# A change to a kernel

A Trainium2 kernel in raw Bass. Each change is traced through the code before it is run; then its result is given, and at the end why.

## The inputs

The reference program's inputs, by name, type and shape:

~~~text
L0_attn_x: float32 [16, 512, 128]
L0_attn_Wq: float32 [128, 128]
L0_attn_bq: float32 [128]
L0_attn_Wk: float32 [128, 128]
L0_attn_bk: float32 [128]
L0_attn_Wv: float32 [128, 128]
L0_attn_bv: float32 [128]
L0_attn_Wp: float32 [128, 128]
L0_attn_bp: float32 [128]
L0_attn_resolve_level: float32 []
L0_ffn_w_gate: int32 [384, 128]
L0_ffn_w_up: int32 [384, 128]
L0_ffn_w_down: int32 [128, 384]
L1_attn_ab: float32 [256, 64]
L1_attn_h_0: float32 [128]
L1_ffn_router_w: float32 [8, 128]
L1_ffn_w1: float32 [8, 512, 128]
L1_ffn_b1: float32 [8, 512]
L1_ffn_w2: float32 [8, 128, 512]
L1_ffn_b2: float32 [8, 128]
~~~

## The kernel

This version passes the check below. Parts that the changes do not touch are left out, as marked.

~~~python
import numpy as np
import concourse.bass as bass
from concourse import mybir
from contextlib import ExitStack
FP32 = mybir.dt.float32
FP32R = mybir.dt.float32r
INT32 = mybir.dt.int32
ALU = mybir.AluOpType
ACT = mybir.ActivationFunctionType
AX = mybir.AxisListType
B, T, C = 16, 512, 128
TT = T // 128
EPS = 1e-5
H, HD = 16, 8
HG = 4
NG = H // HG
GR = HG * HD
VW = 32
VG = HG * VW + 2
FFN = 384
FC = FFN // 128
STEPS = NG * TT
HALF = STEPS // 2
AHEAD = 12
FILL = 384
WAKE = 14
class Resident:
    def __init__(self, nc, ctx):
        self.x = ctx.enter_context(nc.sbuf_tensor("x_all", [128, B * TT, C], FP32))
        self.xn = ctx.enter_context(nc.sbuf_tensor("xn_all", [128, B * TT, C], FP32))
        self.ident = ctx.enter_context(nc.sbuf_tensor("ident", [128, 128], FP32))
def apart(eng, passed):
    eng.sem_inc(passed, 1)
def value_frame():
    f = np.zeros((128, NG, VG), np.float32)
    for i in range(HG):
        f[:, 0::2, VW * i + 1] = 1
        f[:, 1::2, VW * i + 15] = 1
    return f
def layer0(nc, res, dram, load_early):
    with ExitStack() as ctx:
        def sb(name, shape, dt=FP32):
            return ctx.enter_context(nc.sbuf_tensor(name, shape, dt))
        def sem(name):
            return ctx.enter_context(nc.semaphore(name))
# ... lines 46 to 76 left out
        def ps(name, shape):
            return ctx.enter_context(nc.psum_tensor(name, shape, FP32))
# ... lines 79 to 87 left out
        xn_ready = [sem("xn_ready"), sem("xn_out_ready")]
        side_ready, side_free = sem("side_ready"), sem("side_free")
        hi_ready, lo_ready, tanh_ready, h_ready = sem("hi_ready"), sem("lo_ready"), sem("tanh_ready"), sem("h_ready")
        parts_stored = sem("parts_stored")
# ... lines 92 to 100 left out
        def wait(eng, s, v):
            if not isinstance(v, int) or v > 0:
                eng.wait_ge(s, v)
        def h_before(b, f):
            return FC * b + {0: 0, 1: 2 - FC, 2: 1}[f]
        def exps(b, s, i):
            return HG * (STEPS * b + s) + i + 1
        def max_pairs(b, s, u):
            return 2 * (STEPS * b + s + AHEAD) + u + 1
        def qk_landed(b, p):
            return 2 * 16 * ((b - p) // 2 + 1) if isinstance(b, int) else 2 * 8 * (b - p) + 2 * 16
        SIDE = ["v", "g0", "u0", "g1", "u1", "max1", "g2", "u2", "xnT", "proj", "q", "k", "max0", None, None, "down"]
        OF = {"xnT": 2, "q": 2, "k": 2, "proj": -1, "max1": 0}
        HEAD_SIDE = ["bias", "xnT", "q", "k", "v", "g0", "u0", "g1", "u1", "g2", "u2", "down", "max0", "xnT", "q", "k"]
        HEAD_FIRST = 4
        def of(what):
            return OF.get(what, 1)
        def has_side(b, s):
            what = SIDE[s]
            if what is None:
                return False
            return not isinstance(b, int) or 0 <= b + of(what) < B
        def side(b, s):
            if isinstance(b, int):
                return len(HEAD_SIDE) + sum(has_side(a, t) for a in range(b) for t in range(STEPS)) + sum(has_side(b, t) for t in range(s))
            full = sum(w is not None for w in SIDE)
            return side(1, 0) - full + full * b + sum(w is not None for w in SIDE[:s])
        def side_of(b, what):
            return side(b, SIDE.index(what))
        def k_made(b):
            if isinstance(b, int) and b < 2:
                return (HEAD_SIDE.index("k") if b == 0 else len(HEAD_SIDE) - 1) + 1
            return side_of(b - 2, "k") + 1
        def max_group(s):
            return s + AHEAD >= STEPS, (s + AHEAD) % STEPS // TT, s % TT
        def max_pair(u):
            return 2 - 2 * u
        def has_max(b, s):
            return not (isinstance(b, int) and b == B - 1 and max_group(s)[0])
        def bodies(one):
            one(0, 0)
            with nc.Fori(0, (B - 4) // 2, engines=bass.OrderedEngineSet([one.engine.engine]), hint_back_edge=True) as n:
                one(2 * n + 1, 1)
                one(2 * n + 2, 0)
            for b in range(B - 3, B):
                one(b, b % 2)
        def tiles(b):
            return slice(TT * b, TT * b + TT) if isinstance(b, int) else bass.ds(TT * b, TT)
        def tile(b, t):
            return slice(TT * b + t, TT * b + t + 1) if isinstance(b, int) else bass.ds(TT * b + t, 1)
        def is_first(b):
            return isinstance(b, int) and b == 0
        def exists(b):
            return not isinstance(b, int) or b < B
        LOADS = 16 * (7 + 1 + 3 + 2)
        block = ctx.enter_context(nc.Block())
        @block.sync
        def _(sp):
# ... lines 159 to 171 left out
            def store_parts(b):
                for n, (parts, twice, once, hi, lo) in enumerate((("q_parts", slice(0, 3, 2), 1, q_hi, q_lo), ("k_parts", slice(0, 2), 2, k_hi, k_lo))):
                    sp.wait_ge(hi_ready, 2 * b + n + 1)
                    apart(sp, sp_passed)
                    sp.dma_start(dram[parts][:, twice, :], hi[:, None, :].bitcast(FP32).broadcast_to([C, 2, T])).then_inc(parts_stored, 16)
                    sp.wait_ge(lo_ready, 2 * b + n + 1)
                    apart(sp, sp_passed)
                    sp.dma_start(dram[parts][:, once, :], lo[:, :].bitcast(FP32)).then_inc(parts_stored, 16)
            def load_operands(b, p):
                sp.wait_ge(parts_stored, 4 * 16 * (b + 1) + 32)
                apart(sp, sp_passed)
                for op, parts in ((q_op, "q_parts"), (k_op, "k_parts")):
                    sp.dma_start(op[p][:, :, :].bitcast(FP32), dram[parts].rearrange("(g r) a t -> (r a) g t", r=GR)).then_inc(qk_loaded[p], 16)
            def place_maxima(b, p, half):
                sp.wait_ge(max_rows_ready, 2 * b + half + 1)
                for gg in range(2):
                    sp.dma_start(q_op[p][3::16, 2 * half + gg, :].bitcast(FP32), max_rows[half][2 * HG * gg:2 * HG * gg + 2 * HG, :].bitcast(FP32))\
                        .then_inc(max_rows_loaded[half], 16)
            def move_y(b, half):
                sp.wait_ge(y_evacuated, 2 * b + half + 1)
                if half == 0:
                    wait(sp, yT_ready, b)
                sp.dma_start(dram["dens"][half, :, :, :].rearrange("g i t -> i g t"), y_raw[1::16, :]).then_inc(den_stored, 16)
                for gg in range(2):
                    g = 2 * half + gg
                    sp.dma_start(y_rows[GR * g:GR * g + GR, :], y_raw[2 * gg::4, :]).then_inc(y_moved, 16)
# ... lines 198 to 222 left out
            def one(b, par):
                if exists(b + 1):
                    if not is_first(b):
                        sp.wait_ge(exp_scores, exps(b - 1, STEPS - 1, HG - 1))
                        apart(sp, sp_passed)
                    load_operands(b + 1, 1 - par)
                if not is_first(b):
                    move_y(b - 1, 1)
                    spread_inverses(b - 1)
                place_maxima(b, par, 1)
                if is_first(b):
                    load_early(sp)
                move_y(b, 0)
# ... lines 236 to 246 left out
        def _(pool):
# ... lines 248 to 250 left out
            def xn_turned(b):
                if isinstance(b, int) and b < 2:
                    return HEAD_SIDE.index("xnT") + 1 if b == 0 else len(HEAD_SIDE) - HEAD_SIDE[::-1].index("xnT")
                return side_of(b - 2, "xnT") + 1
            def normalise(n, b, k):
                if k == 0 and not is_first(b):
                    pool.wait_ge(side_free, xn_turned(b - 1))
                    apart(pool, pool_passed)
                pool.wait_ge(var_ready[k], n + 1)
# ... lines 260 to 264 left out
                pool.wait_ge(centred_ready[k], n + 1)
                out = res.xn[:, tiles(b), :] if k else xn[:, :, :]
                pool.tensor_tensor(out, centred[k][:, :, :], rstd[k][:, :, :].broadcast_to([128, TT, C]), ALU.mult).then_inc(xn_ready[k], 1)
            def split(b):
                for n, (full, hi, lo) in enumerate(((q_full, q_hi, q_lo), (k_full, k_hi, k_lo))):
                    pool.wait_ge(side_free, k_made(b) - 1 + n)
                    apart(pool, pool_passed)
                    pool.wait_ge(parts_stored, 4 * 16 * b + 32)
                    apart(pool, pool_passed)
                    pool.tensor_copy(hi[:, :], full[:, :]).then_inc(hi_ready, 1)
                    pool.wait_ge(hi_ready, 2 * b + n + 1)
                    pool.tensor_tensor(lo[:, :], full[:, :], hi[:, :].bitcast(FP32), ALU.subtract).then_inc(lo_ready, 1)
            def hidden(b, f, ups):
                pool.wait_ge(side_free, ups)
                pool.tensor_tensor(hT[:, f, :], silu_g[f % 2][:, :], up[f % 2][:, :], ALU.mult).then_inc(h_ready, 1)
            def normalise_y(b):
                pool.wait_ge(y_moved, NG * 16 * (b + 1))
                apart(pool, pool_passed)
                pool.wait_ge(inverse_spread, 16 * (b + 1))
                pool.tensor_tensor(yT[:, :], y_rows[:, :], inverse[:, :], ALU.mult).then_inc(yT_ready, 1)
            def gate_out(b, par, projected):
                pool.wait_ge(side_free, projected)
                pool.tensor_tensor(s_out[:, :, :], s_out[:, :, :], bp_row[:, None, :].broadcast_to([128, TT, C]), ALU.add).then_inc(biased, 1)
                pool.wait_ge(biased, b + 1)
                pool.tensor_tensor(s_out[:, :, :], s_out[:, :, :], gate[par][:, :, :], ALU.mult).then_inc(gated, 1)
                pool.wait_ge(gated, b + 1)
                pool.tensor_tensor(res.x[:, tiles(b), :], s_out[:, :, :], res.x[:, tiles(b), :], ALU.add).then_inc(x1_ready, 1)
# ... lines 292 to 295 left out
            for f in range(FC):
                hidden(0, f, HEAD_SIDE.index(f"u{f}") + 1)
            split(1)
            def one(b, par):
                if exists(b + 2):
                    normalise(b + 2, b + 2, 0)
                if exists(b + 1):
                    hidden(b + 1, 0, side_of(b, "u0") + 1)
                    hidden(b + 1, 1, side_of(b, "u1") + 1)
                if not is_first(b):
                    normalise_y(b - 1)
                if exists(b + 1):
                    hidden(b + 1, 2, side_of(b, "u2") + 1)
                if not is_first(b):
                    gate_out(b - 1, 1 - par, side_of(b, "proj") + 1)
                if exists(b + 2):
                    split(b + 2)
                if not is_first(b):
                    normalise(b - 1, b - 1, 1)
            one.engine = pool
            bodies(one)
            normalise_y(B - 1)
            gate_out(B - 1, (B - 1) % 2, side(B - 1, STEPS) + 1)
            normalise(B - 1, B - 1, 1)
        @block.vector
        def _(dve):
            def norm_stats(n, b, k, ts):
                if 0 in ts:
                    wait(dve, xn_ready[k], n)
                for t in ts:
                    dve.bn_stats(stats[k][:, t, :], res.x[:, tile(b, t), :]).then_inc(norm_step[k], 1)
            def norm_moments(n, k):
                dve.wait_ge(norm_step[k], (TT + 1) * n + TT)
                apart(dve, stats_passed)
                for t in range(TT):
                    last = dve.bn_aggr(moments[k][:, t, :], stats[k][:, t, :])
                last.then_inc(norm_step[k], 1)
                dve.wait_ge(norm_step[k], (TT + 1) * n + TT + 1)
                dve.tensor_scalar(var_eps[k][:, :], moments[k][:, :, 1], EPS, None, ALU.add).then_inc(var_ready[k], 1)
            def maximum(u, count, group, t):
                head = HG * (group % 2) + max_pair(u)
                dve.wait_ge(max_scores, count)
                dve.tensor_reduce(row_max[group // 2][:, t, head:head + 2], ps_max[u][:, :, :], AX.X, ALU.max)\
                   .then_inc(max_done, 1)
            def maxima_parts(n, half, tiles_done, rows_made):
                dve.wait_ge(max_done, tiles_done)
                wait(dve, side_ready, rows_made)
                dve.tensor_copy(max_parts[:, :, :, 0], row_max[half][:, :, :]).then_inc(max_hi_ready, 1)
                dve.wait_ge(max_hi_ready, n + 1)
                dve.tensor_tensor(max_parts[:, :, :, 1], row_max[half][:, :, :], max_parts[:, :, :, 0].bitcast(FP32), ALU.subtract)\
                   .then_inc(max_parts_ready, 1)
            def from_side(what, b, par, n):
                if what[0] == "g":
                    dve.wait_ge(tanh_ready, 4 * b + int(what[1]) + 1)
                    wait(dve, h_ready, h_before(b, int(what[1])))
                    dve.scalar_tensor_tensor(silu_g[int(what[1]) % 2][:, :], tanh_g[:, :], 1.0, ps_side[:, :], ALU.add, ALU.mult).then_inc(side_free, 1)
                elif what == "down":
                    dve.wait_ge(tanh_ready, 4 * b + 4)
                    dve.scalar_tensor_tensor(gate[par][:, :, :], tanh_z[:, :, :], 1.0, side_by_token, ALU.add, ALU.mult).then_inc(side_free, 1)
            def invert(b):
                dve.wait_ge(den_gathered, 16 * (b + 1))
                wait(dve, inverse_stored, 16 * b)
                dve.reciprocal(inverses[:, :], dens[:, :]).then_inc(den_inverted, 1)
# ... lines 359 to 377 left out
            dve.wait_ge(side_ready, 1)
            dve.tensor_tensor(bp_row[:, :], ps_side[:, 0:C], bp_row[:, :], ALU.add).then_inc(side_free, 1)
            for n in range(AHEAD):
                for u in range(2):
# ... lines 382 to 384 left out
                at = HEAD_FIRST + n
                from_side(HEAD_SIDE[at], 1 if at > HEAD_SIDE.index("max0") else 0, 0, at)
            for at in range(HEAD_FIRST + AHEAD, len(HEAD_SIDE)):
                from_side(HEAD_SIDE[at], 1, 0, at)
            def one(b, par):
                for s in range(STEPS):
                    def pair_max(u):
                        if has_max(b, s):
                            _, group, t = max_group(s)
                            maximum(u, max_pairs(b, s, u), group, t)
                    if s == SIDE.index("max1"):
                        before = HEAD_SIDE.index("max0") + 1 if is_first(b) else side_of(b - 1, "max0") + 1
                        maxima_parts(2 * b + 1, 1, 2 * (STEPS * b + STEPS), before)
                    if s == SIDE.index("max0") and exists(b + 1):
                        maxima_parts(2 * b + 2, 0, 2 * (STEPS * b + STEPS + HALF), side_of(b, "max1") + 1)
                    pair_max(0)
                    if s == 0 and not is_first(b):
                        from_side("down", b, par, side(b, 0) - 1)
                    elif s > 0 and has_side(b, s - 1):
                        what = SIDE[s - 1]
                        from_side(what, b + of(what), par if of(what) % 2 == 0 else 1 - par, side(b, s - 1))
                    if s == 2 and exists(b + 2):
                        norm_stats(b + 2, b + 2, 0, (0, 1))
                    if s == 13 and not is_first(b):
                        dve.wait_ge(x1_ready, b)
                        norm_stats(b - 1, b - 1, 1, (0, 1))
                    pair_max(1)
                    if s == 2 and exists(b + 2):
                        norm_stats(b + 2, b + 2, 0, (2, 3))
                    if s == 3 and exists(b + 2):
                        norm_moments(b + 2, 0)
                    if s == 13 and not is_first(b):
                        norm_stats(b - 1, b - 1, 1, (2, 3))
                    if s == 14 and not is_first(b):
                        norm_moments(b - 1, 1)
                    if s == 4 and not is_first(b):
                        invert(b - 1)
            dve.wait_ge(x_loaded, 32)
# ... lines 423 to 430 left out
        def _(act):
            def from_side(what, b, par, n):
# ... lines 433 to 435 left out
                if what == "xnT":
                    act.activation(xnT[:, :], ps_side[:, :], ACT.Copy).then_inc(side_free, 1)
                elif what in ("q", "k"):
                    full, bias = (q_full, bq) if what == "q" else (k_full, bk)
                    wait(act, lo_ready, 2 * b)
                    act.activation(full[:, :], ps_side[:, :], ACT.Identity, bias=bias[:, 0:1]).then_inc(side_free, 1)
                elif what == "proj":
                    wait(act, x1_ready, b)
                    act.activation(s_out[:, :, :], side_by_token, ACT.Copy).then_inc(side_free, 1)
                elif what == "v":
                    if isinstance(b, int) and b == 0:
                        act.wait_ge(frames_loaded, 16 * 2 * TT)
                    frames = v_aug[par][:, :, :, :].rearrange("p t g w -> p (t g) w")[:, :, 0:HG * VW]
                    act.activation(frames.rearrange("p n (i d k) -> p n i d k", i=HG, k=4)[:, :, :, :, 0],
                                   ps_side[:, :].rearrange("p (n i d) -> p n i d", i=HG, d=HD), ACT.Copy).then_inc(side_free, 1)
                elif what[0] == "u":
                    wait(act, h_ready, h_before(b, int(what[1])))
                    act.activation(up[int(what[1]) % 2][:, :], ps_side[:, :], ACT.Copy).then_inc(side_free, 1)
                elif what[0] == "g":
                    act.activation(tanh_g[:, :], ps_side[:, :], ACT.Tanh, scale=0.5).then_inc(tanh_ready, 1)
                elif what == "down":
                    act.activation(tanh_z[:, :, :], side_by_token, ACT.Tanh, scale=0.5).then_inc(tanh_ready, 1)
                elif what[0:3] == "max":
                    half = int(what[3])
                    wait(act, max_rows_loaded[half], 2 * 16 * b)
                    act.activation(max_rows[half][:, :], ps_side[0:4 * HG, :], ACT.Copy).then_inc(side_free, 1)
                    act.wait_ge(side_free, n + 1)
                    act.sem_inc(max_rows_ready, 1)
            act.wait_ge(weights_ready, 1)
            for n, what in enumerate(HEAD_SIDE):
                later = n > HEAD_SIDE.index("max0")
                from_side(what, 1 if later else 0, 1 if later else 0, n)
            def exponential(b, s, i):
                act.wait_ge(exp_scores, exps(b, s, i))
                wait(act, pv_done, STEPS * b + s - 1)
                act.activation(probs[s % 2][:, i, :], ps_exp[i % 2][:, :], ACT.Exp).then_inc(exp_done, 1)
            def evacuate_y(b, half):
                act.wait_ge(pv_done, STEPS * b + HALF * half + HALF)
                wait(act, y_moved, 2 * 16 * (2 * b + half))
                wait(act, den_stored, 16 * (2 * b + half))
                act.activation(y_raw[:, :], ps_y[:, :], ACT.Copy).then_inc(y_evacuated, 1)
            def one(b, par):
                for s in range(STEPS):
                    exponential(b, s, 0)
                    exponential(b, s, 1)
                    if s == 0 and not is_first(b):
                        from_side("down", b, par, side(b, 0) - 1)
                    elif s > 0 and has_side(b, s - 1):
                        what = SIDE[s - 1]
                        from_side(what, b + of(what), par if of(what) % 2 == 0 else 1 - par, side(b, s - 1))
                    exponential(b, s, 2)
                    exponential(b, s, 3)
                    if s == HALF:
                        evacuate_y(b, 0)
                    elif s == 0 and not is_first(b):
                        evacuate_y(b - 1, 1)
            one.engine = act
            bodies(one)
            evacuate_y(B - 1, 1)
            from_side("proj", B - 1, (B - 1) % 2, side(B - 1, STEPS))
        @block.tensor
        def _(pe):
            def wide(out, lhsT, rhs):
                return pe.matmul(out, lhsT, rhs, start=True, stop=True)
            def down(third):
                for t, f in [(t, f) for t in range(TT) for f in range(FC)][TT * third:TT * third + TT]:
                    last = pe.matmul(side_by_token[:, t, :], hT[:, f, 128 * t:128 * t + 128], wd[:, f, :], start=(f == 0), stop=(f == FC - 1))
                return last
            def begin_down(b, n, third):
                if third == 0:
                    wait(pe, side_free, n)
                    pe.wait_ge(h_ready, FC * (b + 1))
                down(third)
            def keep_awake():
                wide(ps_side[:, 0:FILL], wg[:, 0:128], wu[:, 0:FILL])
            def to_side(what, b, par, n):
                if what != "down":
                    wait(pe, side_free, n)
                if what == "bias":
                    pe.wait_ge(weights_ready, 1)
                    last = wide(ps_side[:, 0:C], bv_wide[:, :], wp[:, :])
                elif what == "xnT":
                    if isinstance(n, int) and n < len(HEAD_SIDE):
                        keep_awake()
                    pe.wait_ge(xn_ready[0], b + 1)
                    for t in range(TT):
                        last = pe.transpose(side_by_token[:, t, :], xn[:, t, :], res.ident[:, :])
                elif what in ("q", "k"):
                    last = wide(ps_side[:, :], (wq if what == "q" else wk)[:, :], xnT[:, :])
                elif what == "v":
                    for t in range(TT):
                        last = wide(side_by_token[:, t, :], xnT[:, 128 * t:128 * t + 128], wv[:, :])
                elif what[0] in "gu":
                    f = int(what[1])
                    last = wide(ps_side[:, :], (wg if what[0] == "g" else wu)[:, 128 * f:128 * f + 128], xnT[:, :])
                elif what == "down":
                    last = down(2)
                elif what == "proj":
                    pe.wait_ge(yT_ready, b + 1)
                    for t in range(TT):
                        last = wide(side_by_token[:, t, :], yT[:, 128 * t:128 * t + 128], wp[:, :])
                elif what[0:3] == "max":
                    if isinstance(n, int) and n < len(HEAD_SIDE):
                        keep_awake()
                    pe.wait_ge(max_parts_ready, 2 * b + int(what[3]) + 1)
                    for t in range(TT):
# ... lines 542 to 544 left out
            def rows(i):
                return slice(VW * i, VW * i + VW)
            def scores_for_max(p, group, t, u, count):
                wait(pe, max_done, count - 2)
                for n in range(2):
                    i = max_pair(u) + n
                    last = wide(ps_max[u][:, n, :], q_op[p][rows(i), group, 128 * t:128 * t + 128], k_op[p][rows(i), group, :])
                last.then_inc(max_scores, 1)
            def score_for_exp(b, par, s, i):
                g, t = s // TT, s % TT
                wait(pe, exp_done, exps(b, s, i) - 2)
                wide(ps_exp[i % 2][:, :], k_op[par][rows(i), g, 128 * t:128 * t + 128], q_op[par][rows(i), g, :]).then_inc(exp_scores, 1)
            def weigh_values(b, par, s):
                g, t = s // TT, s % TT
                if s % HALF == 0:
                    wait(pe, y_evacuated, 2 * b + s // HALF)
                for i in range(HG):
                    if i == 0:
                        pe.wait_ge(exp_done, exps(b, s, HG - 1))
                    first = VW * i - 2 * (g % 2)
                    frame = v_aug[par][:, :, :, :].rearrange("p t g w -> p (t g w)")[:, (NG * t + g) * VG + first:(NG * t + g) * VG + first + VW]
                    last = pe.matmul(ps_y[rows(i), :], frame, probs[s % 2][:, i, :], start=(s % HALF == 0), stop=(s % HALF == HALF - 1))
                last.then_inc(pv_done, 1)
            pe.wait_ge(loaded, LOADS)
            for n in range(HEAD_FIRST):
                to_side(HEAD_SIDE[n], 0, 0, n)
            pe.wait_ge(side_free, HEAD_FIRST)
            for _ in range(WAKE):
                keep_awake()
            for n in range(AHEAD):
                if n == 0:
                    pe.wait_ge(qk_loaded[0], qk_landed(0, 0))
                for u in range(2):
                    scores_for_max(0, n // TT, n % TT, u, 2 * n + u + 1)
                at = HEAD_FIRST + n
                if HEAD_SIDE[at] not in ("max0", "xnT"):
                    pe.wait_ge(side_free, at)
                    keep_awake()
                later = at > HEAD_SIDE.index("max0")
                if HEAD_SIDE[at] == "down":
                    begin_down(0, at, 0)
                    begin_down(0, at, 1)
                to_side(HEAD_SIDE[at], 1 if later else 0, 0, at)
            for at in range(HEAD_FIRST + AHEAD, len(HEAD_SIDE)):
                to_side(HEAD_SIDE[at], 1, 0, at)
            def one(b, par):
                for s in range(STEPS):
                    def pair_max(u):
                        if has_max(b, s):
                            following, group, t = max_group(s)
                            p = 1 - par if following else par
                            if u == 0 and t == 0 and group == 0:
                                pe.wait_ge(qk_loaded[p], qk_landed(b + 1 if following else b, p))
                            scores_for_max(p, group, t, u, max_pairs(b, s, u))
                    if s % HALF == 0:
                        pe.wait_ge(max_rows_loaded[s // HALF], 2 * 16 * (b + 1))
                    def second_group():
                        score_for_exp(b, par, s, 2)
                        score_for_exp(b, par, s, 3)
                        pair_max(1)
                    score_for_exp(b, par, s, 0)
                    score_for_exp(b, par, s, 1)
                    pair_max(0)
                    if s:
                        weigh_values(b, par, s - 1)
                    elif not is_first(b):
                        weigh_values(b - 1, 1 - par, STEPS - 1)
                    else:
                        pe.wait_ge(side_free, side(0, 0))
                        keep_awake()
                        keep_awake()
                    late = s == SIDE.index("max1") and is_first(b)
                    if not late:
                        second_group()
                    if s in (STEPS - 3, STEPS - 2) and has_side(b, STEPS - 1):
                        begin_down(b + 1, side(b, STEPS - 1), s - (STEPS - 3))
                    elif has_side(b, s):
                        what = SIDE[s]
                        if what == "max1" and is_first(b):
                            wait(pe, side_free, side(b, s))
                            keep_awake()
                            keep_awake()
                        to_side(what, b + of(what), par if of(what) % 2 == 0 else 1 - par, side(b, s))
                    elif not exists(b + 1):
                        wait(pe, side_free, side(b, s))
                        keep_awake()
                    if late:
                        second_group()
            one.engine = pe
            bodies(one)
            weigh_values(B - 1, (B - 1) % 2, STEPS - 1)
            to_side("proj", B - 1, (B - 1) % 2, side(B - 1, STEPS))
BF16 = mybir.dt.bfloat16
L = 1024
TAPS = 64
FT = L // 2 // 128
E, F = 8, 512
FE = F // 128
KPAD = 128
CG = 4
def transform_tables():
    f = np.arange(L // 2 + 1)
    j = np.arange(1, TAPS + 1)[:, None]
    fwd = np.stack([np.cos(2 * np.pi * j * f / L), -np.sin(2 * np.pi * j * f / L)], 1)
    t = T - 1 - np.arange(T)
    w = np.where(np.arange(L // 2) == 0, 1.0, 2.0)[:, None] / L
    ang = 2 * np.pi * ((np.arange(L // 2)[:, None] * t) % L) / L
    inv = np.stack([w * np.cos(ang), -w * np.sin(ang)], 0).reshape(2, FT, 128, T).transpose(2, 0, 1, 3)
    nyq = ((-1.0) ** t / L)[None, :]
    return fwd.astype(np.float32), np.ascontiguousarray(inv).astype(np.float32), nyq.astype(np.float32)
N_TOK = B * T
UNIT = 256
REGION = N_TOK + UNIT
ROW = C + 4
MAX_UNITS = 2 * N_TOK // UNIT + E
SORTED = E * REGION + MAX_UNITS * UNIT
Y_ROWS = 2 * N_TOK + E * UNIT
def place_tables():
    p = np.arange(128)[:, None]
    fill = np.arange(E * UNIT // 128)[None, :]
    token = T * (np.arange(B * TT) // TT)[None, :] + TT * p + (np.arange(B * TT) % TT)[None, :]
    parts = (np.tile(np.arange(E), (128, 1)), np.tile(np.arange(E) * REGION, (128, 1)), token,
             2 * N_TOK + 128 * fill + p)
    return np.concatenate(parts, 1).astype(np.float32)
def earlier():
    return np.stack([np.triu(np.ones((128, 128)), 1), np.ones((128, 128))], 1).astype(np.float32)
class RouteTables:
    def __init__(self, nc, ctx):
        def sb(name, shape):
            return ctx.enter_context(nc.sbuf_tensor(name, shape, FP32))
        self.taps = sb("taps", [TAPS, 2 * C])
        self.fwd = sb("fwd", [TAPS, 2, L // 2 + 1])
        self.h0 = sb("h0", [C, 1])
        self.rw = sb("rw", [C, E])
        self.tables = sb("tables", [128, 2 * E + B * TT + E * UNIT // 128])
        self.before = sb("before_f", [128, 2, 128])
        self.loaded = ctx.enter_context(nc.semaphore("tables_loaded"))
        self.LOADS = 16 * 6
    def load(self, sp, dram):
        for dst, src in ((self.taps, "abT"), (self.fwd, "fwd"), (self.rw, "rwT"),
                         (self.tables, "place_tables"), (self.before, "earlier")):
            sp.dma_start(dst[:, :] if len(dst.shape) == 2 else dst[:, :, :], dram[src]).then_inc(self.loaded, 16)
        sp.dma_start(self.h0[:, :], dram["h0"].rearrange("(c a) -> c a", a=1)).then_inc(self.loaded, 16)
class ExpertWeights:
    def __init__(self, nc, ctx):
        self.w1 = ctx.enter_context(nc.sbuf_tensor("w1", [C, E, F], FP32))
        self.w2 = ctx.enter_context(nc.sbuf_tensor("w2", [128, E, FE, C], FP32))
        self.b1 = ctx.enter_context(nc.sbuf_tensor("b1", [128, E, FE], FP32))
        self.b2 = ctx.enter_context(nc.sbuf_tensor("b2", [128, E, C], FP32))
        self.loaded = ctx.enter_context(nc.semaphore("weights_loaded"))
        self.LOADS = 16 * 4
    def load(self, sp, dram):
        sp.dma_start(self.w1[:, :, :], dram["w1T"]).then_inc(self.loaded, 16)
        sp.dma_start(self.w2[:, :, :, :], dram["w2T"]).then_inc(self.loaded, 16)
        sp.dma_start(self.b1[:, :, :], dram["b1T"]).then_inc(self.loaded, 16)
        sp.dma_start(self.b2[:, :, :], dram["b2"].rearrange("(a e) c -> a e c", a=1).broadcast_to([128, E, C])).then_inc(self.loaded, 16)
def route_and_convolve(nc, res, dram, s_all, early, weights):
    with ExitStack() as ctx:
        def sb(name, shape, dt=FP32):
            return ctx.enter_context(nc.sbuf_tensor(name, shape, dt))
        def ps(name, shape):
            return ctx.enter_context(nc.psum_tensor(name, shape, FP32))
        def sem(name):
            return ctx.enter_context(nc.semaphore(name))
# ... lines 709 to 723 left out
        NQ = C // CG
# ... lines 725 to 737 left out
        FILL = E * UNIT // 128
        rw, tables, before_f = early.rw, early.tables, early.before
        before = sb("before", [128, 2, 128], BF16)
# ... lines 741 to 769 left out
        STEPS_R = 10
        SCATTERS = 2 * TT
        block = ctx.enter_context(nc.Block())
        def wait(eng, s, v):
            if not isinstance(v, int) or v > 0:
                eng.wait_ge(s, v)
        def tiles(b):
            return slice(TT * b, TT * b + TT) if isinstance(b, int) else bass.ds(TT * b, TT)
        def at(q):
            return slice(CG * q, CG * q + CG) if isinstance(q, int) else bass.ds(CG * q, CG)
        ROUTED, PER = 6, 3
        assert 2 + PER * (B - ROUTED) == NQ
        def fill(eng, experts):
            eng.wait_ge(fill_placed, 1)
            for e in experts:
                start = eng.value_load(fill_starts[0:1, e:e + 1], min_val=e * REGION, max_val=e * REGION + N_TOK)
                eng.dma_start(dram["sorted"][bass.ds(start, UNIT), :].rearrange("(j p) c -> p j c", p=128), fill_rows[:, 2 * e:2 * e + 2, :])\
                   .then_inc(fill_stored, 16)
        def load_ends(eng):
            eng.wait_ge(units_ready, 1)
            ends[eng] = [eng.value_load(units[0:1, e:e + 1], min_val=e, max_val=MAX_UNITS) for e in range(E + 1)]
        def only_route(eng, one):
            with eng.Fori(1, ROUTED // 2) as n:
                one(2 * n, 0)
                one(2 * n + 1, 1)
        def bodies(eng, one):
            def at_b(b, par):
                one(b, PER * b + 2 - PER * ROUTED, par, par)
            at_b(ROUTED, 0)
            at_b(ROUTED + 1, 1)
            with eng.Fori(ROUTED // 2 + 1, B // 2 - 1) as n:
                at_b(2 * n, 0)
                at_b(2 * n + 1, 1)
            at_b(B - 2, 0)
            at_b(B - 1, 1)
# ... lines 805 to 811 left out
            def one(q, p):
                wait(sp, convolved, q - 1)
                src = bass.AP(dram["k_pad"].tensor, CG * (KPAD + T) * q, [[1, 128], [KPAD + T, CG], [1, T]])
                sp.dma_start(toep[p][:, :, :], src).then_inc(toep_loaded[p], 16)
# ... lines 816 to 825 left out
        def _(act):
            act.wait_ge(cleared, 1)
            def fetch_now(b, p):
                wait(act, x_turned, b - 1)
                apart(act, act_passed)
                act.activation(xn_now[p][:, :, :], res.xn[:, tiles(b), :], ACT.Copy).then_inc(now_ready, 1)
            def fetch_rows(b, p):
                if not isinstance(b, int) or b >= 2:
                    act.wait_ge(scattered[p], 8 * SCATTERS * (b - p))
                    apart(act, act_passed)
                for k in range(2):
                    last = act.activation(rows[k][p][:, :, 0:C], res.xn[:, tiles(b), :], ACT.Copy)
                last.then_inc(rows_ready, 1)
            def copy_x(b, p):
                act.wait_ge(x_turned, b + 1)
                act.activation(xnT_now[p][:, :], ps_x[:, :], ACT.Copy).then_inc(x_copied, 1)
            def exp(b, p):
                act.wait_ge(gap_ready, b + 1)
                act.activation(gap[p][:, :, :], gap[p][:, :, :], ACT.Exp).then_inc(gap_exp, 1)
            def reverse(q, p):
                act.wait_ge(convolved, q + 1)
                wait(act, time_turned, q - 1)
                act.activation(by_time[p][:, :], ps_t[p][:, ::-1], ACT.Copy).then_inc(time_copied, 1)
# ... lines 849 to 858 left out
            def route(b, par):
                fetch_now(b, par)
                copy_x(b, par)
                exp(b, par)
                fetch_rows(b, par)
# ... lines 864 to 866 left out
            def one(b, q, par, p):
                fetch_now(b, par)
                reverse(q, p)
                copy_x(b, par)
                reverse(q + 1, 1 - p)
                exp(b, par)
                reverse(q + 2, p)
                fetch_rows(b, par)
# ... lines 875 to 878 left out
        def _(pe):
            def turn_x(b, p):
                pe.wait_ge(now_ready, b + 1)
                wait(pe, x_copied, b)
                for t in range(TT):
                    last = pe.transpose(ps_x[:, 128 * t:128 * t + 128], xn_now[p][:, t, :], res.ident[:, :])
                last.then_inc(x_turned, 1)
            def score(b, p):
                pe.wait_ge(x_copied, b + 1)
                wait(pe, hot_ready, b)
                for t in range(TT):
                    last = pe.matmul(ps_s[:, t, :], xnT_now[p][:, 128 * t:128 * t + 128], rw[:, :], start=True, stop=True)
                last.then_inc(scored, 1)
            def rank_tokens(b):
                pe.wait_ge(hot_ready, b + 1)
                for t in range(TT):
                    pe.matmul(ps_rank[:, t, :], before[:, 0, :], hot_both[:, t, :], start=True, stop=(t == 0))
                    for u in range(t):
                        pe.matmul(ps_rank[:, t, :], before[:, 1, :], hot_both[:, u, :], start=False, stop=(u == t - 1))
                for t in range(TT):
                    last = pe.matmul(ps_rank[:, TT, :], before[:, 1, :], hot_both[:, t, :], start=(t == 0), stop=(t == TT - 1))
                last.then_inc(ranked, 1)
            def product(q, p):
                pe.wait_ge(picked_in, q + 1)
                pe.wait_ge(toep_loaded[p], 16 * (q // 2 + 1) if isinstance(q, int) else 8 * (q - p) + 16)
                wait(pe, time_copied, q - 1)
                for u in range(TT // 2):
                    for i in range(CG):
                        last = pe.matmul(ps_t[p][32 * i:32 * i + 32, 0:T - 256 * u], inputs[p][:, u, i, :, :].rearrange("p h b -> p (h b)"),
                                         toep[p][:, i, 256 * u:], start=(u == 0), stop=(u == TT // 2 - 1))
                last.then_inc(convolved, 1)
            def turn(q, p):
                pe.wait_ge(time_copied, q + 1)
                wait(pe, spread, q - 1)
                for t in range(TT):
                    last = pe.transpose(ps_b[p][:, t, :, :].rearrange("p c b -> p (c b)"), by_time[p][:, 128 * t:128 * t + 128], res.ident[:, :])
                last.then_inc(time_turned, 1)
# ... lines 916 to 923 left out
            def route(b, par):
                turn_x(b, par)
                score(b, par)
                rank_tokens(b)
# ... lines 928 to 930 left out
            for f in range(FT):
                for part in range(2):
                    pe.matmul(ps_k[:, :], ratio[:, part, f, :], inv[:, part, f, :], start=(f == 0 and part == 0), stop=False)
            pe.matmul(ps_k[:, :], nyq_ratio[0:1, :], nyq_row[0:1, :], start=False, stop=True).then_inc(inverted, 1)
            only_route(pe, route)
            product(0, 0)
            product(1, 1)
            def one(b, q, par, p):
                product(q, p)
                turn(q - 2, p)
                turn_x(b, par)
                product(q + 1, 1 - p)
                turn(q - 1, 1 - p)
                score(b, par)
                product(q + 2, p)
                turn(q, p)
                rank_tokens(b)
# ... lines 948 to 952 left out
        def _(dve):
            xn = res.xn[:, :, :].rearrange("p (b t) c -> p t b c", b=B)
            s_out = s_all[:, :, :].rearrange("p (b t) c -> p t b c", b=B)
            def pick(q, p):
                wait(dve, convolved, q - 1)
                for t in range(TT):
                    last = dve.tensor_copy(inputs[p][:, t // 2, :, t % 2, :].rearrange("p c b -> p b c"), xn[:, t, :, at(q)])
                last.then_inc(picked_in, 1)
            def out(q, p):
                dve.wait_ge(time_turned, q + 1)
                for t in range(TT):
                    last = dve.tensor_copy(s_out[:, t, :, at(q)], ps_b[p][:, t, :, 0:B].rearrange("p c b -> p b c"))
                last.then_inc(evens_out, 1)
                dve.wait_ge(evens_out, q + 1)
                for t in range(1, TT):
                    last = dve.tensor_tensor(s_out[:, t, :, at(q)], ps_b[p][:, t - 1, :, B:].rearrange("p c b -> p b c"), s_out[:, t, :, at(q)], ALU.add)
                last.then_inc(spread, 1)
# ... lines 970 to 981 left out
            def step_done(ins, b, n):
                ins.then_inc(step, 1)
                dve.wait_ge(step, STEPS_R * b + n)
# ... lines 985 to 1001 left out
            def place_tokens(b, p):
                if not isinstance(b, int) or b >= 2:
                    dve.wait_ge(scattered[p], 8 * SCATTERS * (b - p))
                for k in range(2):
# ... lines 1006 to 1025 left out
            def div_done(ins):
                ins.then_inc(div_step, 1)
                divisions[0] += 1
                dve.wait_ge(div_step, divisions[0])
# ... lines 1030 to 1049 left out
            def route(b, par):
                choose(b, par)
                place_tokens(b, par)
# ... lines 1053 to 1059 left out
            def one(b, q, par, p):
                def pick_on(q, p):
                    if not isinstance(q, int) or q < NQ:
                        pick(q, p)
                pick_on(q + 2, p)
                out(q - 2, p)
                pick_on(q + 3, 1 - p)
                out(q - 1, 1 - p)
                choose(b, par)
                pick_on(q + 4, p)
                out(q, p)
                place_tokens(b, par)
            bodies(dve, one)
            def done(ins, n):
                ins.then_inc(fill_step, 1)
                dve.wait_ge(fill_step, n)
# ... lines 1076 to 1093 left out
            def scatter(b, p):
                pool.wait_ge(rows_ready, b + 1)
                pool.wait_ge(placed, b + 1)
                apart(pool, pool_passed)
                for k in range(2):
                    for t in range(TT):
                        pool.indirect_dma_start(dram["sorted"], bass.IndirectOffsetOnAxis(place[k][p][:, t:t + 1], 0), rows[k][p][:, t, :], None)\
                            .then_inc(scattered[p], 16)
# ... lines 1102 to 1110 left out
def experts(nc, res, dram, ends, weights):
    with ExitStack() as ctx:
        def sb(name, shape, dt=FP32):
            return ctx.enter_context(nc.sbuf_tensor(name, shape, dt))
        def sem(name):
            return ctx.enter_context(nc.semaphore(name))
# ... lines 1117 to 1124 left out
        ps_x = ctx.enter_context(nc.psum_tensor("ps_unit_x", [128, UNIT], FP32))
        ps_h = [ctx.enter_context(nc.psum_tensor(f"ps_h{f}", [128, 512], FP32)) for f in range(FE)]
        ps_o = [ctx.enter_context(nc.psum_tensor(f"ps_o{i}", [128, 512], FP32)) for i in range(2)]
# ... lines 1128 to 1133 left out
        def over_units(eng, one):
            first = ends[eng]
            for e in range(E):
                with eng.Fori(first[e], first[e + 1]) as n:
                    one(e, n)
            return first[E]
        @block.sync
        def _(sp):
            def load(row):
                for i in range(2):
                    at = slice(row + 128 * i, row + 128 * i + 128) if isinstance(row, int) else bass.ds(row + 128 * i, 128)
                    sp.dma_start(rows[i][:, :], dram["sorted"][at, :]).then_inc(x_loaded, 16)
            first = ends[sp]
            for e in range(E):
                with sp.Fori(0, first[e + 1] - first[e]) as i:
                    sp.wait_ge(copied, first[e] + i + 1)
                    load(i * UNIT + e * REGION)
            sp.wait_ge(copied, first[E] + 1)
            load(0)
        @block.tensor
        def _(pe):
            def turn(n):
                pe.wait_ge(x_loaded, 2 * 16 * (n + 1))
                for i in range(2):
                    last = pe.transpose(ps_x[:, 128 * i:128 * i + 128], rows[i][:, 0:C], res.ident[:, :])
                last.then_inc(turned, 1)
# ... lines 1160 to 1177 left out
        def _(act):
            act.sem_inc(h_ready, FE)
            act.wait_ge(weights.loaded, weights.LOADS)
            def one(e, n):
                for f in range(FE):
                    act.wait_ge(h_scores, FE * n + f + 1)
                    act.activation(hidden[:, f, :], ps_h[f][:, 0:UNIT], ACT.Gelu, bias=b1[:, e, f:f + 1]).then_inc(h_ready, 1)
            over_units(act, one)
        @block.vector
        def _(dve):
# ... lines 1188 to 1191 left out
            def keep(n):
                dve.wait_ge(turned, n + 1)
                dve.tensor_copy(xT[:, :], ps_x[:, :])
                for i in range(2):
                    at = slice(i, i + 1) if isinstance(n, int) else bass.ds(2 * n + i, 1)
                    last = dve.tensor_copy(tails[:, at, :].rearrange("p a c -> p (a c)"), rows[i][:, C:C + 2])
                last.then_inc(copied, 1)
            def one(e, n):
                keep(n + 1)
                for i in range(2):
                    dve.wait_ge(o_ready[i], n + 1)
                    dve.tensor_tensor(biased[i][:, :], ps_o[i][:, 0:C], b2[:, e, :], ALU.add).then_inc(biased_ready[i], 1)
                    dve.wait_ge(stored[i], 16 * (n + 1))
                    dve.tensor_copy(goes_to[i][:, :], tails[:, bass.ds(2 * n + i, 1), 0:1].rearrange("p a c -> p (a c)"))
                    dve.wait_ge(biased_ready[i], n + 2)
                    dve.tensor_scalar(result[i][:, :], biased[i][:, :], tails[:, bass.ds(2 * n + i, 1), 1:2].rearrange("p a c -> p (a c)"), None, ALU.mult)\
                       .then_inc(result_ready[i], 1)
# ... lines 1209 to 1211 left out
        def _(pool):
            for i in range(2):
                pool.dma_start(result[i][:, :], dram["ident"]).then_inc(stored[i], 16)
            def one(e, n):
                for i in range(2):
                    pool.wait_ge(result_ready[i], n + 1)
                    apart(pool, pool_passed)
                    pool.indirect_dma_start(dram["y"], bass.IndirectOffsetOnAxis(goes_to[i][:, 0:1], 0), result[i][:, :], None)\
                        .then_inc(stored[i], 16)
            total = over_units(pool, one)
            for i in range(2):
                pool.wait_ge(stored[i], 16 * total + 16)
def combine(nc, res, dram, s_all):
    with ExitStack() as ctx:
        def sb(name, shape, dt=FP32):
            return ctx.enter_context(nc.sbuf_tensor(name, shape, dt))
        def sem(name):
            return ctx.enter_context(nc.semaphore(name))
# ... lines 1230 to 1239 left out
        def _(sp):
            y_rows = dram["y"].rearrange("(n p t) c -> p n (t c)", p=128, t=TT)
            for b in range(B):
                sp.dma_start(y_first[:, b, :], y_rows[:, b, :]).then_inc(y_loaded[b], 16)
                sp.dma_start(y_second[:, b, :], y_rows[:, B + b, :]).then_inc(y_loaded[b], 16)
            out = dram["out"].rearrange("b (t p) c -> p (b t) c", p=128)
            for b in range(B):
                sp.wait_ge(out_ready, b + 1)
                sp.dma_start(out[:, TT * b:TT * b + TT, :], res.x[:, TT * b:TT * b + TT, :]).then_inc(out_stored, 16)
            sp.wait_ge(out_stored, 16 * B)
        @block.scalar
        def _(act):
            for b in range(B):
                act.wait_ge(mixed_ready, b + 1)
                if b >= 2:
                    act.wait_ge(gated_ready, b - 1)
                act.activation(gate[b % 2][:, :], y_first[:, b, :], ACT.Silu).then_inc(silu_ready, 1)
        @block.vector
        def _(dve):
            def mix(b):
                dve.wait_ge(y_loaded[b], 32)
                dve.tensor_tensor(y_first[:, b, :], y_first[:, b, :], y_second[:, b, :], ALU.add).then_inc(mixed_ready, 1)
            def gate_s(b):
                dve.wait_ge(silu_ready, b + 1)
                dve.tensor_tensor(s_by_batch[:, b, :], gate[b % 2][:, :], s_by_batch[:, b, :], ALU.mult).then_inc(gated_ready, 1)
            def finish(b):
                dve.wait_ge(gated_ready, b + 1)
                dve.tensor_tensor(x_by_batch[:, b, :], s_by_batch[:, b, :], x_by_batch[:, b, :], ALU.add).then_inc(out_ready, 1)
# ... lines 1268 to 1274 left out
    def t(a, *axes):
        return np.ascontiguousarray(np.transpose(a, axes or None))
# ... lines 1277 to 1289 left out
def build(nc, dram):
# ... lines 1291 to 1298 left out
    dram["k_pad"] = nc.dram_tensor("k_pad_scratch", [C, KPAD + T], FP32).ap()
    dram["dens"] = nc.dram_tensor("scratch_dens", [2, 2, HG, T], FP32).ap()
    dram["q_parts"] = nc.dram_tensor("q_parts_scratch", [C, 4, T], FP32).ap()
    dram["k_parts"] = nc.dram_tensor("k_parts_scratch", [C, 4, T], FP32).ap()
    dram["inverses"] = nc.dram_tensor("scratch_inverses", [H, T], FP32).ap()
    dram["sorted"] = nc.dram_tensor("sorted_scratch", [SORTED, ROW], FP32).ap()
    dram["y"] = nc.dram_tensor("y_scratch", [Y_ROWS, C], FP32).ap()
    with ExitStack() as ctx:
# ... lines 1307 to 1309 left out
        s_all = ctx.enter_context(nc.sbuf_tensor("s_all", [128, B * TT, C], FP32))
# ... lines 1311 to 1314 left out
def kernel(**inputs):
    import concourse.bacc as _bacc
    from concourse.bass_utils import run_bass_kernel_spmd as _run
    nc = _bacc.Bacc("TRN2", target_bir_lowering=False, num_devices=1)
    arrays, dram = {}, {}
    for name, value in laid_out({k: np.asarray(v) for k, v in inputs.items()}).items():
        value = np.ascontiguousarray(value)
        arrays[f"in_{name}_dram"] = value
        dram[name] = nc.dram_tensor(f"in_{name}_dram", value.shape, mybir.dt.from_np(value.dtype), kind="ExternalInput").ap()
    dram["out"] = nc.dram_tensor("out_0_dram", (B, T, C), FP32, kind="ExternalOutput").ap()
    build(nc, dram)
    return _run(nc, [arrays], core_ids=[0]).results[0]["out_0_dram"]
~~~

## The check

Each version is built for the chip and then run in the instruction-level simulator with its race detector on. The run must end, and the outputs must be finite and agree with the reference within bounds. A version can fail by a data race, a semaphore race, a deadlock, NaN or inf, wrong values, a read of memory that it has not written, or a refusal by the build. The simulator fills memory that was never written with NaN and refuses most reads of bytes that still belong to an earlier tile.

## Change 1, to the kernel above

~~~diff
--- before.py
+++ after.py
@@ -602,20 +602,21 @@
                         score_for_exp(b, par, s, 2)
                         score_for_exp(b, par, s, 3)
                         pair_max(1)
+                    def values():
+                        if s:
+                            weigh_values(b, par, s - 1)
+                        elif not is_first(b):
+                            weigh_values(b - 1, 1 - par, STEPS - 1)
+                        else:
+                            pe.wait_ge(side_free, side(0, 0))
+                            keep_awake()
+                            keep_awake()
                     score_for_exp(b, par, s, 0)
                     score_for_exp(b, par, s, 1)
                     pair_max(0)
-                    if s:
-                        weigh_values(b, par, s - 1)
-                    elif not is_first(b):
-                        weigh_values(b - 1, 1 - par, STEPS - 1)
-                    else:
-                        pe.wait_ge(side_free, side(0, 0))
-                        keep_awake()
-                        keep_awake()
-                    late = s == SIDE.index("max1") and is_first(b)
-                    if not late:
-                        second_group()
+                    late = s in (0, SIDE.index("max1")) and is_first(b)
+                    if late:
+                        values()
                     if s in (STEPS - 3, STEPS - 2) and has_side(b, STEPS - 1):
                         begin_down(b + 1, side(b, STEPS - 1), s - (STEPS - 3))
                     elif has_side(b, s):
@@ -628,8 +629,9 @@
                     elif not exists(b + 1):
                         wait(pe, side_free, side(b, s))
                         keep_awake()
-                    if late:
-                        second_group()
+                    second_group()
+                    if not late:
+                        values()
             one.engine = pe
             bodies(one)
             weigh_values(B - 1, (B - 1) % 2, STEPS - 1)
~~~

### Trace

1. Hunks, in order.
 - Hunk 1a: the `weigh_values`/warm-up branch moves into a closure `values()`. It touches `ps_y`, `probs`, `v_aug`, `pv_done`, `y_evacuated`, `exp_done`, and in batch 0 `ps_side` with `side_free`.
 - Hunk 1b: `late` becomes true at s = 0 and s = 5 of batch 0; `values()` then runs before the side product. The early `second_group()` is removed.
 - Hunk 2: `second_group()` always follows the side product (`ps_exp`, `ps_max[1]`, `exp_scores`, `max_scores`); `values()` comes last when not late.
 No shape, semaphore or operand is new. Only the TensorE order within a step changes.

2. New order for an ordinary step s: scores 0 and 1, `pair_max(0)`, side s, scores 2 and 3, `pair_max(1)`, weigh(s-1). The old order put weigh(s-1) and the second group before side s. Two things need testing: whether any wait now precedes what feeds it, and whether anyone used `side_ready` as proof that weigh(s-1) or scores 2/3 had finished.

3. Side s waits `side_free >= side(b, s)`, so side s-1 must be evacuated. On ScalarE that occurs in step s after `exponential(b, s, 0)` and `(b, s, 1)`. Those need scores 0 and 1, issued before the side, and `pv_done >= 16b+s-1`. `weigh_values(b, s-2)` is what brings `pv_done` to 16b+s-1, and it is issued at the end of step s-1. For s = 6, b = 1: the wait is 21, and weigh(1, 4) is issued at the end of step 5. No cycle.

4. On VectorE, side s-1 of kind g is read after `pair_max(0)` of step s and before `pair_max(1)`. `pair_max(0)` is issued before side s, and `pair_max(1)` of step s-1 was issued in step s-1. VectorE therefore never needs the second group of step s before freeing side s-1.

5. Can the maxima sides block? At s = 5, `maxima_parts` waits `max_done >= 2*(16b+16)`, which is 32 for b = 0. The head gives 24 and steps 0 to 3 give 8, all issued. At s = 12 the wait is 48 for b = 0: 24 plus 2*12 from steps 0 to 11, and the second group of step 11 is already issued. VectorE does this before its own `pair_max(0)`, so the side's `max_parts_ready` wait is met without the delayed second group.

6. Scores 2 and 3 wait `exps(b, s, i) - 2`, the exponentials 0 and 1 of the same step. Scores 0 and 1 of step s+1 wait for exponentials 2 and 3 of step s, which follow the evacuation of side s-1, already freed. `pair_max(1)` waits `max_done >= count - 2`: the previous step's last VectorE reduction. All are satisfiable.

7. Weigh at the half boundaries. `weigh_values(b, 0)` at the end of step 1 waits `y_evacuated >= 2b`, given by `evacuate_y(b-1, 1)` at the end of ScalarE step 0. That waits `pv_done >= 16b`, given by weigh(b-1, 15) at the end of TensorE step 0. Between them stands only side 0, which waits for "down", freed by VectorE after its step-0 `pair_max(0)`; that is issued earlier. At step 9, weigh(b, 8) needs `2b+1`, from `evacuate_y(b, 0)` after weigh(b, 7) at the end of step 8. Side 9, proj, waits `yT_ready >= b`, which depends on the evacuation of batch b-1 and not on weigh(b, 8).

8. Side 8 (xnT) now precedes weigh(b, 7) and waits `xn_ready[0] >= b+3`. GpSimd's `normalise(b+2)` opens its batch, fed by VectorE statistics at steps 2 and 3. Nothing there needs weigh(b, 7). The left-out lines of `normalise` are not altered by the diff.

9. Does the write of `v_aug` now race? Side v at step 0 is for batch b+1, buffer `1 - par`. `weigh_values(b - 1, 1 - par, STEPS - 1)` reads that buffer, and it used to be issued before the v product; now it comes after. So `side_ready` for v no longer proves the read finished. This is a lost ordering and needs another.

10. ScalarE evacuates v at s = 1, after `exponential(b, 1, 0)`. That call has `wait(act, pv_done, STEPS * b + s - 1)`, i.e. `pv_done >= 16b`. weigh(b-1, 15) is increment number 16(b-1)+16 = 16b, on the last of its four matmuls, and the Trainium skill's TensorE page states that matmuls complete in program order. `evacuate_y(b-1, 1)` waits the same count even earlier. For b = 1: 16 needed, and the sixteenth increment is weigh(0, 15). The write comes after the read. For b = 0 the v write fills buffer 1, which no weigh has read. The race closes.

11. `probs[s % 2]`: exponentials of step s+1 overwrite what weigh(s-1) reads, and they wait `pv_done >= 16b+s`, exactly that weigh's increment. Moving weigh to the step's end keeps this exact. `ps_y` is guarded by the count in step 7.

12. `q_op`/`k_op`: `load_operands(b + 1, 1 - par)` waits `exps(b-1, 15, 3)`, incremented by the last score reading that buffer; weigh reads neither. `place_maxima` follows maxima that VectorE derived from every max product of that half, so `pair_max(1)` being later does not expose a read.

13. "down" is accumulated over steps 13, 14 and 15 in `ps_side`. `begin_down` at s = 13 waits for max0's evacuation, which ScalarE does after exponentials 0 and 1 of step 13. It also waits `h_ready`, whose last product needs u2 of step 7. Between the thirds, the matmuls go to `ps_exp`, `ps_max` and `ps_y`. The group left open at t = 1, f = 0 sits in the `ps_side` bank, and the skill's PSUM page limits a start's clear to the written bank. `keep_awake` cannot intervene, since in these steps' loop, `one(b, par)`, it is reached only where batch b+1 does not exist, or in the batch-0 cases at s = 0 and 5.

14. Batch 0, s = 0: `values()` runs first, waits `side_free >= 16`, and overwrites `ps_side` with filler; the v product then overwrites that. Had s = 0 not been in `late`, the filler would have followed v and spoiled it. At s = 5 the order is weigh(4), side, second group, as before the change. Step 4 ends with weigh(3) and step 6 ends with weigh(5), so no weigh is skipped or doubled.

15. Last batch: side max1 at s = 5 and proj at s = 9 remain; the other steps wait `side_free` and run filler before the second group. At s = 10 proj is freed by ScalarE after exponentials 0 and 1, already fed. weigh(15, 14) ends step 15 and the tail issues weigh(15, 15). Proj for batch 15 follows as before.

16. VectorE at s = 13 waits `x1_ready >= b` before `pair_max(1)`. That needs proj freed at ScalarE step 10, long since issued. `side_free` is incremented by two engines, but each side still waits for the previous count, so increments stay ordered. The left-out start of `from_side` and end of `to_side` are unchanged and carry no verdict here.

17. Weighing: the order changes but every count is still met by an earlier issue. The riskiest access is the v write into `v_aug[1 - par]` against weigh(b-1, 15), and it is closed by `wait(act, pv_done, STEPS * b + s - 1)` at s = 1. No fault is found, so the forecast is a pass; the remaining risk is an unseen dependence in the omitted lines.

Verdict before the run: it passes the check (chance of passing: 89 in 100).

### Result

The version passed the check.

## Why change 1 passed

A near version deadlocked:

~~~text
DeadlockException: Deadlock detected!
simulate(): machine quiescent with 50 timeline(s) still parked — deadlock:
  core 0 I-118: parked on SemWait { wait: SyncWait { sync_type: semaphore, id: 133, ant_name: Some("max_rows_ready"), wait_mode: sem_ge_imm, wait_value: Some(2), wait_reg: None }, receive_overhead_ns: 0 }
  core 0 I-2072: parked on SemWait { wait: SyncWait { sync_type: semaphore, id: 136, ant_name: Some("exp_scores"), wait_mode: sem_ge_imm, wait_value: Some(5), wait_reg: None }, receive_overhead_ns: 8 }
[cut]
~~~

From that version to this one:

~~~diff
--- before.py
+++ after.py
@@ -609,5 +609,5 @@
                             weigh_values(b - 1, 1 - par, STEPS - 1)
                         else:
-                            pe.wait_ge(side_free, side(0, 1))
+                            pe.wait_ge(side_free, side(0, 0))
                             keep_awake()
                             keep_awake()
@@ -615,5 +615,5 @@
                     score_for_exp(b, par, s, 1)
                     pair_max(0)
-                    late = s == SIDE.index("max1") and is_first(b)
+                    late = s in (0, SIDE.index("max1")) and is_first(b)
                     if late:
                         values()
~~~

The easiest place to break is batch 0, step 0, where `values()` runs the filler `keep_awake()`. The filler writes `ps_side`, the buffer the v product also writes.

`late = s in (0, SIDE.index("max1")) and is_first(b)` puts `values()` before v. `pe.wait_ge(side_free, side(0, 0))` then asks for 16, the length of `HEAD_SIDE`, so no step-1 evacuation is needed.

The near version ran the filler after v, so it had to wait for v's evacuation: `side(0, 1)` is 17. ScalarE frees v at s = 1, after `exponential(b, s, 0)` and `exponential(b, s, 1)`. The first needs `exps(0, 1, 0)` = 5, but TensorE issues that fifth score only after its wait for 17. The message prints exactly `exp_scores` with `wait_value: Some(5)`. TensorE's own parked wait is cut, so the message does not name that half of the cycle; it follows from the printed code. The `max_rows_ready` wait for 2 matches `place_maxima(0, 0, 1)` and is likely downstream.

The rule comes from the code: an in-order engine must not wait for an evacuation that needs its own later product.

For `v_aug`, `wait(act, pv_done, STEPS * b + s - 1)` asks for 16b at s = 1, the increment of `weigh_values(b - 1, 1 - par, STEPS - 1)`.

On a chip. No chip run of this version is shown, and a pass in the simulator leaves that open.

The trace in hindsight. The forecast was right. Step 14 decided it, by placing the filler before v with a wait for 16; steps 9 and 10 close the lost ordering on `v_aug`, and step 11 shows that the ordering on `probs` was kept. Step 14 tested the overwrite, but not the deadlock that a wait for 17 would bring.

Step 7 is false in "Between them stands only side 0": scores 2 and 3 and `pair_max(1)` also precede weigh(b-1, 15) in step 0. Step 6 shows that their waits are met.

Steps 8 and 16 touch left-out lines of `normalise` and `from_side`. The result settles, for the simulator, the doubt of step 17 about an unseen dependence.

To carry over. When a product is moved ahead of filler matmuls that share its PSUM buffer on an in-order engine, check both that the filler cannot overwrite the product and that any wait for its evacuation does not depend on scores issued after that wait.
